# A change to a kernel

A Trainium2 kernel in raw Bass. Each change is traced through the code before it is run; then its result is given, and at the end why.

## The inputs

From the reference program:

~~~python
kernel_name = 'mk_xattn_ffn_d2_seqx_r8_7a8386'
~~~

The reference program's inputs, by name, type and shape:

~~~text
x: float32 [8, 128, 128]
ctx_768: float32 [8, 128, 96]
L0_xattn_Wq: float32 [128, 512]
L0_xattn_Wk: float32 [96, 512]
L0_xattn_Wv: float32 [96, 512]
L0_xattn_Wo: float32 [512, 128]
L0_xattn_bo: float32 [128]
L0_ffn_Wg: float32 [128, 8]
L0_ffn_W1: float32 [8, 128, 256]
L0_ffn_W2: float32 [8, 128, 256]
L0_ffn_W3: float32 [8, 256, 128]
L1_xattn_Wq: float32 [128, 128]
L1_xattn_bq: float32 [128]
L1_xattn_Wk: float32 [96, 128]
L1_xattn_bk: float32 [128]
L1_xattn_Wv: float32 [96, 128]
L1_xattn_bv: float32 [128]
L1_xattn_Wo: float32 [128, 128]
L1_xattn_bo: float32 [128]
L1_ffn_k0: bool [256, 512]
L1_ffn_k1: bool [512, 512]
L1_ffn_k2: bool [512, 128]
L1_ffn_s0: float32 []
L1_ffn_s1: float32 []
L1_ffn_s2: float32 []
~~~

## The kernel

This version passes the check below. Parts that the changes do not touch are left out, as marked.

~~~python
from contextlib import ExitStack
import concourse.bass as bass
from concourse import mybir
F32 = mybir.dt.float32
F32R = mybir.dt.float32r
I32 = mybir.dt.int32
U32 = mybir.dt.uint32
U8 = mybir.dt.uint8
ALU = mybir.AluOpType
ACT = mybir.ActivationFunctionType
X = mybir.AxisListType.X
P = 128
NB = 8
NP = NB // 2
TG = 512
NT = NB * P // TG
C = 128
CK = 96
CK1 = CK + 1
H0, D0 = 8, 64
I0 = H0 * D0
NC0 = I0 // P
E = 8
HID = 256
NH = HID // P
H1, D1 = 16, 8
NG = 4
NS = 4
VW = 32
F1, F2 = 512, 512
EPS = 1e-5
RSQRT_SEED = 0x5F3759DF
def f32(ap):
    return ap.bitcast(F32)
def program(nc, a, out):
    with ExitStack() as ctx:
        def sb(name, shape, dt=F32):
            return ctx.enter_context(nc.sbuf_tensor(name, shape, dt))
        def sem(name):
            return ctx.enter_context(nc.semaphore(name))
# ... lines 41 to 47 left out
        ctxT_hi = sb("ctxT_hi", [CK1, NB * P], F32R)
        ctxT_lo = sb("ctxT_lo", [CK1, NB * P], F32R)
# ... lines 50 to 84 left out
        top = sb("top", [P, NB, 8])
# ... lines 86 to 90 left out
        gs = sb("gs", [P, NB])
# ... lines 92 to 100 left out
        wk1 = sb("wk1", [CK1, C])
        wk1_hi, wk1_lo = wk0_hi, wk0_lo
# ... lines 103 to 110 left out
        row_i = sb("row_i", [P, 1], I32)
        bit_i = sb("bit_i", [P, 3], I32)
        is_lo = sb("is_lo", [P, 3])
        sign = sb("sign", [P, 3])
        part = sb("part", [P, 2, TG], F32R)
        k_st = sb("k_st", [P, NG, NB * P], F32R)
        h_a = sb("h_a", [P, 2, NG, TG], F32R)
# ... lines 118 to 128 left out
        scale = sb("scale", [P, 3])
        scale2 = sb("scale2", [P, 3])
        h_c = sb("h_c", [P, 2, F1 // P, TG], F32R)
        uT = kT0[:, 0:2, :].rearrange("p t (c n) -> p t c n", c=NH)
        silu = kT0[:, 2, :].rearrange("p (c n) -> p c n", c=NH)
        relu = kT0[:, :, :].rearrange("p t (c n) -> p (t c) n", c=2)
        lgT = kT0[0:E, 3, :]
        v1 = v0[:, :, 0:C]
        v_a = qo[:, :, :, :].rearrange("p z a (b h d) -> p (z a b) h d", h=H1, d=VW)
        q_all = h_c[:, :, :, :].rearrange("p s k n -> p (s k n)").rearrange("p (g n) -> p g n", g=NG)
        top_w = probs[:, :, :, :].rearrange("p s h k -> p s (h k)")[:, :, 0:TG].rearrange("p s (g m) -> p s g m", g=NG)
        q_sh = h_a[:, 0, 0:2, :]
        p1T = probsT[:, :, :, :].rearrange("p a (r g) q -> p a r g q", r=2)
        h_b = k_st[:, :, :].rearrange("p (s g) (u n) -> p s (g u) n", s=2, u=2)
        D_ORDER = ([(0, 0, m) for m in range(4)] + [(1, 0, 0), (1, 0, 1), (1, 0, 2), (0, 1, 0), (0, 1, 1), (0, 1, 2),
                    (0, 1, 3), (1, 0, 3)] + [(1, 1, m) for m in range(4)] + [(2, 0, 0), (2, 1, 0)])
# ... lines 145 to 147 left out
        ps = ctx.enter_context(nc.psum_tensor("ps", [P, 8, 512], F32))
        D_POOL = (0, 2, 8)
        D_BANK = (1, 0, 2, 3, 4, 5)
        ND = len(D_BANK)
        def lo_count(n):
            return sum((m in D_POOL) == (n in D_POOL) for m in range(n + 1))
        M0 = 6
        NK1 = 2 * NP
        LN_BANK = ((M0, 5), (4, M0 + 1), (3, M0 + 1), (0, M0 + 1))
        S_BANK, E_BANK, W_BANK = 0, 2, 4
        def q_bank(n):
            return n if n < NG else 5 + 2 * (n % 2)
        def t_bank(b):
            return 5 if b < NB - 1 else M0
        def o_cols(b):
            return (W_BANK, 0) if b < NB - 1 else (M0, P)
# ... lines 164 to 167 left out
        const_ok, zeros_ok, split_w0, split_w1, masks = (sem(n) for n in (
            "const_ok", "zeros_ok", "split_w0", "split_w1", "masks"))
# ... lines 170 to 172 left out
        ln_st, ln_mv, ln_nw, ln_seed, ln_rs, ln_nm, ln_xn, ln_ps, ln_hi, ln_lo = (sem(n) for n in (
            "ln_st", "ln_mv", "ln_nw", "ln_seed", "ln_rs", "ln_nm", "ln_xn", "ln_ps", "ln_hi", "ln_lo"))
        xb0, xb1 = sem("xb0"), sem("xb1")
        a_q_ps, a_qe, a_qo, a_s, a_max, a_exp, a_pt_ps, a_pt_v, a_pt_a, a_o, a_rs, a_norm, a_oT, a_wo, a_x = (
            sem("a_" + n) for n in ("q_ps", "qe", "qo", "s", "max", "exp", "pt_ps", "pt_v", "pt_a", "o", "rs", "norm",
                                    "oT", "wo", "x"))
        g_T, g_lT, g_ps, g_lg, g_top, g_idx, g_f, g_d, g_e, g_s, g_w, g_pick, g_sel, g_ok = (
            sem("g_" + n) for n in ("T", "lT", "ps", "lg", "top", "idx", "f", "d", "e", "s", "w", "pick", "sel", "ok"))
        b_hi, b_lo, b_h, b_g, b_silu, b_u, b_y, b_acc = (
            sem("b_" + n) for n in ("hi", "lo", "h", "g", "silu", "u", "y", "acc"))
        k1_ps, k1_part, k1_st, v1_ps, v1_ok = (sem(n) for n in ("k1_ps", "k1_part", "k1_st", "v1_ps", "v1_ok"))
        c_q_ps, c_part, c_q, c_v, c_s, c_max, c_w, c_qa, c_st, c_exp, c_o, c_ov, c_ovT, c_rs, c_norm, \
            c_oT_ps, c_oT, c_wo, c_x = (
                sem("c_" + n) for n in ("q_ps", "part", "q", "v", "s", "max", "w", "qa", "st", "exp", "o",
                                        "ov", "ovT", "rs", "norm", "oT_ps", "oT", "wo", "x"))
        d_w, d_ps, d_relu_a, d_relu_v, d_yT, d_hi, d_lo, d_lo_p, d_y, d_yT_ps, d_x = (
            sem("d_" + n) for n in ("w", "ps", "relu_a", "relu_v", "yT", "hi", "lo", "lo_p", "y", "yT_ps", "x"))
        A = a
        def stacked(ap):
            return ap[:, :].rearrange("c (h p d) -> c h p d", p=NS, d=D1)
        def repeated(ap):
            return ap[:, :].rearrange("c (h d) -> c h d", d=D1).unsqueeze(2).to_broadcast([ap.shape[0], H1, NS, D1])
        def row(ap, n):
            return ap.rearrange("(o c) -> o c", o=1).to_broadcast([n, ap.shape[0]])
        block = ctx.enter_context(nc.Block())
        @block.sync
        def _(sp):
            sp.dma_start(ctx_sb[:, :, :], A["ctx_768"].rearrange("b t c -> t b c")).then_inc(ld_ctx, 16)
            sp.dma_start(wv0[:, :], A["L0_xattn_Wv"]).then_inc(ld_v0, 16)
            sp.dma_start(x_sb[:, :, :], A["x"].rearrange("b t c -> t b c")).then_inc(ld_x, 16)
            for dst, src in ((wk0, A["L0_xattn_Wk"]), (wq0, A["L0_xattn_Wq"]),
                             (wo0[:, :, :], A["L0_xattn_Wo"].rearrange("(k p) c -> p k c", p=P)),
# ... lines 205 to 211 left out
            for dst, src in ((k0_i[:, :, :], A["L1_ffn_k0"].rearrange("(k p) c -> p k c", p=P)),
# ... lines 213 to 215 left out
                             (scale[:, 2:3], row(A["L1_ffn_s2"], P))):
                sp.dma_start(dst, src).then_inc(ld_d, 16)
            def load_up(e, buf):
                sp.dma_start(w12[:, buf, 0:HID], A["L0_ffn_W1"][bass.ds(e, 1)].rearrange("o p h -> p (o h)")).then_inc(ld_up[buf], 16)
                sp.dma_start(w12[:, buf, HID:2 * HID], A["L0_ffn_W2"][bass.ds(e, 1)].rearrange("o p h -> p (o h)")).then_inc(ld_up[buf], 16)
            def load_down(e, buf):
                sp.dma_start(w3[:, buf, :, :], A["L0_ffn_W3"][bass.ds(e, 1)].rearrange("o (k p) c -> p (o k) c", p=P)).then_inc(ld_down[buf], 16)
            sp.wait_ge(split_w0, 2)
            for buf in range(2):
                load_up(buf, buf)
                load_down(buf, buf)
            with sp.Fori(1, E // 2) as i:
                for buf in range(2):
                    sp.wait_ge(b_lo, i * 2 + (buf - 1))
                    load_up(i * 2 + buf, buf)
                    sp.wait_ge(b_y, i * 4 + (2 * buf - 2))
                    load_down(i * 2 + buf, buf)
            for t in range(NT):
                sp.wait_ge(d_x, t + 1)
                sp.dma_start(out[t * 4:t * 4 + 4].rearrange("b t c -> t b c"),
                             fin[:, t, :].rearrange("p (b c) -> p b c", c=C)).then_inc(stored, 16)
            sp.wait_ge(stored, 16 * NT)
        @block.gpsimd
        def _(pool):
            step = [0]
            def chain(ins):
                step[0] += 1
                ins.then_inc(pool_step, 1)
                pool.wait_ge(pool_step, step[0])
            def ln_root(s, t):
                pool.wait_ge(ln_seed, s)
                bs = slice(4 * t, 4 * t + 4)
                v, y, h, z = ve[:, bs], rs[:, bs], nt[:, bs], nu[:, bs]
                chain(pool.tensor_tensor(h, y, y, ALU.mult))
                chain(pool.tensor_tensor(h, h, v, ALU.mult))
                chain(pool.tensor_scalar(z, h, -10.0 / 3, None, ALU.add))
                chain(pool.tensor_tensor(z, z, h, ALU.mult))
                chain(pool.tensor_scalar(z, z, 5.0, None, ALU.add))
                chain(pool.tensor_tensor(y, z, y, ALU.mult))
                chain(pool.tensor_tensor(h, y, y, ALU.mult))
                chain(pool.tensor_tensor(h, h, v, ALU.mult))
                chain(pool.tensor_scalar(h, h, -0.5 * 0.375 ** 3, 1.5 * 0.375, ALU.mult, ALU.add))
                pool.tensor_tensor(y, h, y, ALU.mult).then_inc(ln_rs, 1)
            def ln_scale(s, t):
                pool.wait_ge(ln_rs, s)
                for b in range(4 * t, 4 * t + 4):
                    pool.tensor_scalar(xn[:, b, :], x_sb[:, b, :], meanvar[:, b, 0:1], rs[:, b:b + 1],
                                       ALU.subtract, ALU.mult).then_inc(ln_xn, 1)
# ... lines 264 to 275 left out
            for w, hi, lo in ((wk0, wk0_hi, wk0_lo), (wq0, wq0_hi, wq0_lo)):
                rows = w.shape[0]
                chain(pool.tensor_copy(hi[0:rows, :], w))
                pool.tensor_tensor(lo[0:rows, :], w, f32(hi[0:rows, :]), ALU.subtract).then_inc(split_w0, 1)
            pool.wait_ge(ld_x, 16)
            for b in range(NB):
                pool.wait_ge(ln_xn, b + 1)
                pool.tensor_tensor(x_sb[:, b, :], x_sb[:, b, :], bo0[:, :], ALU.add).then_inc(xb0, 1)
            pool.wait_ge(ld_w1, 16 * 8)
            def split_repeated(w, hi, lo):
                chain(pool.tensor_copy(stacked(hi), repeated(w)))
                chain(pool.tensor_tensor(stacked(lo), repeated(w), stacked(f32(hi)), ALU.subtract))
                chain(pool.memset(stacked(f32(hi))[:, :, NS - 1, :], 0.0))
                pool.memset(stacked(f32(lo))[:, :, NS - 1, :], 0.0).then_inc(split_w1, 1)
            pool.wait_ge(k0_ps, NC0 * NT)
            split_repeated(wk1, wk1_hi, wk1_lo)
            pool.wait_ge(split_w1, 1)
            chain(pool.memset(stacked(f32(wk1_hi))[CK:CK1, :, NS - 1, 0:1], 1.0))
            pool.memset(f32(ones_r[:, :]), 1.0).then_inc(split_w1, 1)
            pool.memset(f32(bq1_s[:, :]), 0.0).then_inc(split_w1, 1)
            def split_expert(e, buf):
                pool.wait_ge(ld_up[buf], (e - buf) * 16 + 32)
                if not isinstance(e, int) or e >= 2:
                    pool.wait_ge(b_g, e * 4 - 4)
                pool.tensor_tensor(w12_hi[:, buf, :], w12[:, buf, :], zero[:, :].to_broadcast([P, 2 * HID]),
                                   ALU.add).then_inc(b_hi, 1)
                pool.wait_ge(b_hi, e + 1)
                pool.tensor_tensor(w12_lo[:, buf, :], w12[:, buf, :], f32(w12_hi[:, buf, :]), ALU.subtract).then_inc(b_lo, 1)
            split_expert(0, 0)
            split_expert(1, 1)
            pool.wait_ge(ld_d, 16 * 6)
            pool.tensor_scalar(d1_w[:, :, :], k1_u[:, :, :], 2.0, -1.0, ALU.mult, ALU.add).then_inc(d_w, 1)
            pool.tensor_scalar(d2_w[:, :, :], k2_u[:, :, :], 2.0, -1.0, ALU.mult, ALU.add).then_inc(d_w, 1)
            pool.wait_ge(a_q_ps, 2 * NP)
            split_repeated(wq1, wq1_hi, wq1_lo)
            ln_root(1, 0)
            pool.wait_ge(a_wo, NB)
            with pool.Fori(1, E // 2) as i:
                for buf in range(2):
                    split_expert(i * 2 + buf, buf)
            pool.memset(top_w, 0.0).then_inc(zeros_ok, 1)
            chain(pool.memset(qo[:, :, :, :], 0.0))
            chain(pool.memset(v_a[:, :, :, D1:D1 + 1], 1.0))
            pool.wait_ge(v1_ok, NT)
            pool.tensor_copy(v_a[:, :, :, 0:D1], v1.rearrange("p b (h d) -> p b h d", d=D1)).then_inc(c_v, 1)
            for b in range(NB):
                if b == 4:
# ... lines 323 to 337 left out
        def _(pe):
            def keep_clock(n, bank):
                for _ in range(2 * n):
                    pe.matmul(ps[:, bank, 0:P], ones[:, 0:1].to_broadcast([P, P]), ones[:, :], start=True, stop=True)
            def split3(dst, w_hi, w_lo, x_hi, x_lo, start=True, stop=True):
                pe.matmul(dst, w_hi, x_hi, start=start, stop=False)
                pe.matmul(dst, w_hi, x_lo, start=False, stop=False)
                return pe.matmul(dst, w_lo, x_hi, start=False, stop=stop)
            def ln_transposes(s, t):
                for k in range(4):
                    pe.wait_ge(ln_xn, NB * s + 4 * t + k + 1)
                    ins = pe.transpose(ps[:, LN_BANK[s][t], k * P:(k + 1) * P], xn[:, 4 * t + k, :], ident[:, :])
                ins.then_inc(ln_ps, 1)
# ... lines 351 to 365 left out
            def k0_keys(t, k, bank):
                sl = slice(t * TG, (t + 1) * TG)
                split3(ps[:, bank, :], wk0_hi[0:CK, k * P:(k + 1) * P], wk0_lo[0:CK, k * P:(k + 1) * P],
                       ctxT_hi[0:CK, sl], ctxT_lo[0:CK, sl]).then_inc(k0_ps, 1)
# ... lines 370 to 379 left out
            def a_queries(p):
                for m in range(2):
                    for k in (2 * m, 2 * m + 1):
                        ins = split3(ps[:, M0 + m, (k % 2) * 2 * P:(k % 2 + 1) * 2 * P],
                                     wq0_hi[:, k * P:(k + 1) * P], wq0_lo[:, k * P:(k + 1) * P],
                                     xT_hi[:, bass.ds(p * 2 * P, 2 * P)], xT_lo[:, bass.ds(p * 2 * P, 2 * P)])
                    ins.then_inc(a_q_ps, 1)
            def a_scores(p, j):
                for h in range(H0):
                    if j == 0 and h % 4 == 0:
                        pe.wait_ge(a_qe if h == 0 else a_qo, p + 1)
                    rows, k = slice(h % 2 * D0, (h % 2 + 1) * D0), h // 2
                    b = p * 2 + j
                    ins = pe.matmul(ps[:, 2 * j + h % 2, k * P:(k + 1) * P], q0[rows, k, j * P:(j + 1) * P],
                                    kT0[rows, k, b * P:(b + 1) * P], start=True, stop=True)
                ins.then_inc(a_s, 1)
# ... lines 396 to 415 left out
            def a_out(p, j, last):
                bank = (M0 if last else 4) + j
                pe.wait_ge(a_oT, p * 2 + j + 1)
                for k in range(NC0):
                    ins = pe.matmul(ps[:, bank, 0:C], oT[:, j, k * P:(k + 1) * P], wo0[:, k, :],
                                    start=(k == 0), stop=(k == NC0 - 1))
                ins.then_inc(a_wo, 1)
            def a_step(p, first, last):
                if not last:
                    if first:
                        pe.wait_ge(k0_ok_v, 5)
                    a_queries(p + 1)
                    if not first:
                        pe.wait_ge(a_x, p * 2)
                    a_probs_turn(p, 0)
                    a_scores(p + 1, 0)
                else:
                    pe.wait_ge(a_x, p * 2)
                    a_probs_turn(p, 0)
                    for t in range(NT):
                        for b in range(4):
                            bs = (4 * t + b) * P
                            ins = pe.matmul(ps[:, t, b * C:(b + 1) * C], ctxT[:, bs:bs + P], wv1[:, :],
                                            start=True, stop=True)
                        ins.then_inc(v1_ps, 1)
                a_probs_turn(p, 1)
                a_values(p, 0)
                if not last:
                    a_scores(p + 1, 1)
                a_values(p, 1)
                if last:
                    ln_transposes(1, 0)
                a_out(p, 0, last)
                a_out(p, 1, last)
# ... lines 450 to 456 left out
            a_scores(0, 0)
            pe.wait_ge(ln_lo, NT)
            pe.wait_ge(ln_hi, NT)
            k0_keys(1, 1, 5)
            a_scores(0, 1)
            k0_keys(1, 2, M0)
            k0_keys(1, 3, M0 + 1)
            a_step(0, True, False)
            for p in range(1, NP - 1):
                a_step(p, False, False)
            a_step(NP - 1, False, True)
            def k1_keys(i, m):
                for k in range(2):
                    gs, cols = slice((2 * m + k) * P, (2 * m + k + 1) * P), bass.ds(i * 2 * P, 2 * P)
                    ins = split3(ps[:, M0 + m, k * 2 * P:(k + 1) * 2 * P], wk1_hi[:, gs], wk1_lo[:, gs],
                                 ctxT_hi[:, cols], ctxT_lo[:, cols])
                ins.then_inc(k1_ps, 1)
            pe.wait_ge(masks, 4)
            def gate_logits(t):
                split3(ps[0:E, 5 - t, :], wg_hi[:, :], wg_lo[:, :],
                       xT_hi[:, t * TG:(t + 1) * TG], xT_lo[:, t * TG:(t + 1) * TG]).then_inc(g_T, 1)
            def b_hidden(q, buf, t, chunks=range(NH)):
                for c in chunks:
                    v = q * NH + c
                    if not (isinstance(q, int) and q == 0):
                        pe.wait_ge(b_u, v - 1)
                    sl = slice(t * TG, (t + 1) * TG)
                    for half, bank, s in ((0, c, b_h), (HID, 2 + c, b_g)):
                        w = slice(half + c * P, half + (c + 1) * P)
                        split3(ps[:, bank, :], w12_hi[:, buf, w], w12_lo[:, buf, w],
                               xT_hi[:, sl], xT_lo[:, sl]).then_inc(s, 1)
            def b_down(q, slot, buf, i):
                pe.wait_ge(ld_down[buf], i * 16 + 16)
                pe.wait_ge(b_u, q * NH + NH)
                for k in range(4):
                    for c in range(NH):
                        ins = pe.matmul(ps[:, 4 + slot, k * C:(k + 1) * C], uT[:, slot, c, k * P:(k + 1) * P],
                                        w3[:, buf, c, :], start=(c == 0), stop=(c == NH - 1))
                ins.then_inc(b_y, 1)
            pe.wait_ge(ln_lo, 2 + 1)
            pe.wait_ge(b_lo, 1)
            pe.wait_ge(v1_ok, NT)
            b_hidden(0, 0, 0)
            gate_logits(0)
            ln_transposes(1, 1)
            pe.wait_ge(split_w1, 4)
            k1_keys(0, 0)
            keep_clock(3, 4)
            pe.wait_ge(ln_lo, 2 * NT)
            gate_logits(1)
            b_hidden(1, 0, 1, (0,))
            pe.wait_ge(g_lT, NT)
            for b in range(NB):
                ins = pe.transpose(ps[:, 5, b * E:(b + 1) * E], lgT[:, b * P:(b + 1) * P], ident[0:E, 0:E])
            ins.then_inc(g_ps, 1)
            b_hidden(1, 0, 1, (1,))
            def b_pair(i, last):
                b_down(i * 4, 0, 0, i)
                pe.wait_ge(b_lo, i * 2 + 2)
                b_hidden(i * 4 + 2, 1, 0)
                b_down(i * 4 + 1, 1, 0, i)
                b_hidden(i * 4 + 3, 1, 1)
                k1_keys(i, 1)
                b_down(i * 4 + 2, 0, 1, i)
                pe.wait_ge(b_lo, i * 2 + 3)
                b_hidden(i * 4 + 4, 0, 0)
                b_down(i * 4 + 3, 1, 1, i)
                if last:
                    pe.wait_ge(b_lo, E)
                    b_hidden(i * 4 + 5, 1, 0)
                else:
                    b_hidden(i * 4 + 5, 0, 1)
                k1_keys(i + 1, 0)
            with pe.Fori(0, NP - 2) as i:
                b_pair(i, False)
            b_pair(NP - 2, True)
            q = 2 * E - 4
            b_down(q, 0, 0, NP - 1)
            b_hidden(q + 2, 0, 1)
            b_down(q + 1, 1, 1, NP - 1)
            b_hidden(q + 3, 1, 1)
            b_down(q + 2, 0, 0, NP - 1)
            b_down(q + 3, 1, 1, NP - 1)
            keep_clock(3, M0 + 1)
            ln_transposes(2, 0)
            k1_keys(NP - 1, 1)
            keep_clock(4, M0)
            def c_queries(n):
                g, t = n % NG, n // NG
                bank = q_bank(n)
                pe.wait_ge(ln_lo, 2 * NT + t + 1)
                pe.wait_ge(ln_hi, 2 * NT + t + 1)
                if n >= NG + 2:
                    pe.wait_ge(c_q, n - 1)
                gs, sl = slice(g * P, (g + 1) * P), slice(t * TG, (t + 1) * TG)
                split3(ps[:, bank, :], wq1_hi[:, gs], wq1_lo[:, gs], xT_hi[:, sl], xT_lo[:, sl], stop=False)
                pe.matmul(ps[:, bank, :], bq1_s[:, gs], ones_r[:, :], start=False, stop=True).then_inc(c_q_ps, 1)
            def c_scores(b, a):
                if a == 0 and b in (0, 4):
# ... lines 556 to 704 left out
        def _(act):
            def table(function):
                act.activation(warm[:, :], zero[:, :], function)
            def ln_hi_copy(s, t):
                act.wait_ge(ln_ps, NT * s + t + 1)
                sl = slice(t * TG, (t + 1) * TG)
                act.activation(xT_hi[:, sl], ps[:, LN_BANK[s][t], :], ACT.Copy).then_inc(ln_hi, 1)
# ... lines 712 to 727 left out
            def a_query_copy(n):
                act.wait_ge(a_q_ps, n + 2)
                act.activation(q0[:, 2:4, :], ps[:, M0 + 1, :].rearrange("p (k t) -> p k t", k=2), ACT.Copy,
                               scale=D0 ** -0.5).then_inc(a_qo, 1)
            def a_exp_heads(p, j):
                act.wait_ge(a_max, p * 2 + j + 1)
                for h in range(H0):
                    ins = act.activation(probs[:, j, h, :], ps[:, 2 * j + h % 2, (h // 2) * P:(h // 2 + 1) * P], ACT.Exp,
                                         bias=negmax[:, j, h:h + 1], scale=1.0, accum_out=sums[:, j, h:h + 1])
                ins.then_inc(a_exp, 1)
            def a_oT_copy(p, j):
                act.wait_ge(a_o, p * 2 + j + 1)
                act.activation(oT[:, j, :], ps[:, M0 + j, :], ACT.Copy).then_inc(a_oT, 1)
            def a_probsT_copy(p, j):
                act.wait_ge(a_pt_ps, p * 2 + j + 1)
                for m in range(j, 2):
                    act.activation(probsT[:, j, 4 * m:4 * m + 4, :].rearrange("p h k -> p (h k)"), ps[:, 4 + m, :],
                                   ACT.Copy).then_inc(a_pt_a, 1)
            def a_step(p, last):
                if not last:
                    a_query_copy(p * 2 + 2)
                a_probsT_copy(p, 0)
                a_probsT_copy(p, 1)
                if not last:
                    a_exp_heads(p + 1, 0)
                a_oT_copy(p, 0)
                a_oT_copy(p, 1)
                if last:
                    for k in range(NT):
                        act.wait_ge(v1_ps, k + 1)
                        act.activation(v1[:, 4 * k:4 * k + 4, :], ps[:, k, :].rearrange("p (b c) -> p b c", c=C),
                                       ACT.Copy).then_inc(v1_ok, 1)
                    ln_hi_copy(1, 0)
                else:
                    a_exp_heads(p + 1, 1)
# ... lines 763 to 771 left out
            def b_silu_step(q):
                for c in range(NH):
                    v = q * NH + c
                    act.wait_ge(b_h, v + 1)
                    if not (isinstance(q, int) and q == 0):
                        act.wait_ge(b_u, v - 1)
                    act.activation(silu[:, c, :], ps[:, c, :], ACT.Silu).then_inc(b_silu, 1)
            def k1_signed(i, m):
                act.wait_ge(k1_ps, i * 2 + (m + 1))
                act.activation(part[:, m, :], ps[:, M0 + m, :], ACT.Copy, scale=sign[:, 1:2]).then_inc(k1_part, 1)
            def gate_copy(t):
                act.wait_ge(g_T, t + 1)
                act.activation(lgT[:, t * TG:(t + 1) * TG], ps[0:E, 5 - t, :], ACT.Copy).then_inc(g_lT, 1)
            b_silu_step(0)
            ln_hi_copy(1, 1)
            gate_copy(0)
            gate_copy(1)
            b_silu_step(1)
            act.wait_ge(masks, 10)
            k1_signed(0, 0)
            act.wait_ge(g_d, 1)
            act.activation(gw[:, 1, :], gd[:, :], ACT.Sigmoid).then_inc(g_w, 1)
            table(ACT.Silu)
            with act.Fori(0, NP - 1) as i:
                b_silu_step(i * 4 + 2)
                b_silu_step(i * 4 + 3)
                k1_signed(i, 1)
                b_silu_step(i * 4 + 4)
                b_silu_step(i * 4 + 5)
                k1_signed(i + 1, 0)
            b_silu_step(2 * E - 2)
            b_silu_step(2 * E - 1)
            table(ACT.Exp)
            def c_query_signed(n):
                act.wait_ge(c_q_ps, n + 1)
                if n >= 2:
                    act.wait_ge(c_q, n - 1)
                else:
                    act.wait_ge(k1_st, NK1 - 1 + n)
                act.activation(part[:, n % 2, :], ps[:, q_bank(n), :], ACT.Copy,
                               scale=sign[:, 0:1]).then_inc(c_part, 1)
            ln_hi_copy(2, 0)
            k1_signed(NP - 1, 1)
            for n in range(NG):
                c_query_signed(n)
            def c_exp_half(b, a):
                act.wait_ge(c_st, 2 * b + a + 1)
                act.activation(p1T[:, a, :, :, :].rearrange("p r g q -> p r (g q)"), ps[:, E_BANK:E_BANK + 2, :], ACT.Exp,
                               scale=D1 ** -0.5).then_inc(c_exp, 1)
            def c_tail(b, stage):
                if stage == 0:
                    act.wait_ge(c_o, 2 * b + 2)
                    act.activation(ov[:, :], ps[:, M0 + b % 2, :], ACT.Copy).then_inc(c_ov, 1)
                else:
                    act.wait_ge(c_oT_ps, b + 1)
                    act.activation(o1T[:, :], ps[:, t_bank(b), 0:P], ACT.Copy).then_inc(c_oT, 1)
# ... lines 828 to 877 left out
        def _(dve):
            nwt = [0]
            def ln_stats(b):
                dve.bn_stats(stats[:, b:b + 1, :].rearrange("p o s -> p (o s)") if isinstance(b, int) else
                             stats[:, bass.ds(b, 1), :].rearrange("p o s -> p (o s)"),
                             x_sb[:, b, :] if isinstance(b, int) else
                             x_sb[:, bass.ds(b, 1), :].rearrange("p o c -> p (o c)")).then_inc(ln_st, 1)
            def newton(ins):
                nwt[0] += 1
                ins.then_inc(ln_nw, 1)
                dve.wait_ge(ln_nw, nwt[0])
            def ln_moments(s, t):
                for b in range(4 * t, 4 * t + 4):
                    dve.wait_ge(ln_st, NB * s + b + 1)
                    dve.bn_aggr(meanvar[:, b, :], stats[:, b, :]).then_inc(ln_mv, 1)
            def ln_guess(s, t):
                bs = slice(4 * t, 4 * t + 4)
                ln_moments(s, t)
                dve.wait_ge(ln_mv, NB * s + 4 * t + 4)
                newton(dve.tensor_scalar(ve[:, bs], meanvar[:, bs, 1], EPS, None, ALU.add))
                newton(dve.tensor_scalar(nt[:, bs].bitcast(I32), ve[:, bs].bitcast(I32), 1, None, ALU.logical_shift_right))
                ins = dve.tensor_scalar(rs[:, bs].bitcast(I32), nt[:, bs].bitcast(I32), -1.0, float(RSQRT_SEED), ALU.mult, ALU.add)
                return ins
            def ln_seed_pool(s, t):
                ln_guess(s, t).then_inc(ln_seed, 1)
            def ln_root(s, t):
                bs = slice(4 * t, 4 * t + 4)
                newton(ln_guess(s, t))
                newton(dve.tensor_tensor(nt[:, bs], rs[:, bs], rs[:, bs], ALU.mult))
                newton(dve.tensor_tensor(nu[:, bs], nt[:, bs], ve[:, bs], ALU.mult))
                newton(dve.scalar_tensor_tensor(nt[:, bs], nu[:, bs], -10.0 / 3, nu[:, bs], ALU.add, ALU.mult))
                newton(dve.scalar_tensor_tensor(rs[:, bs], nt[:, bs], 5.0, rs[:, bs], ALU.add, ALU.mult))
                newton(dve.tensor_tensor(nt[:, bs], rs[:, bs], rs[:, bs], ALU.mult))
                newton(dve.scalar_tensor_tensor(nu[:, bs], nt[:, bs], -0.5 * 0.375 ** 3, ve[:, bs], ALU.mult, ALU.mult))
                newton(dve.scalar_tensor_tensor(rs[:, bs], nu[:, bs], 1.5 * 0.375, rs[:, bs], ALU.add, ALU.mult))
            def ln_scale(t):
                for b in range(4 * t, 4 * t + 4):
                    dve.tensor_scalar(xn[:, b, :], x_sb[:, b, :], meanvar[:, b, 0:1], rs[:, b:b + 1],
                                      ALU.subtract, ALU.mult).then_inc(ln_xn, 1)
            def ln_low(s, t):
                dve.wait_ge(ln_hi, NT * s + t + 1)
                sl = slice(t * TG, (t + 1) * TG)
                dve.tensor_tensor(xT_lo[:, sl], ps[:, LN_BANK[s][t], :], f32(xT_hi[:, sl]), ALU.subtract).then_inc(ln_lo, 1)
# ... lines 921 to 931 left out
            def k0_copy(t, k, bank):
                dve.wait_ge(k0_ps, NC0 * t + k + 1)
                dve.tensor_copy(kT0[:, k, t * TG:(t + 1) * TG], ps[:, bank, :]).then_inc(k0_ok_v, 1)
# ... lines 935 to 937 left out
            def small_weights():
                dve.wait_ge(ld_d, 16 * 6)
                dve.tensor_tensor(d0_w[:, :], k0_u[:, 0, :], k0_u[:, 1, :], ALU.subtract).then_inc(d_w, 1)
                dve.tensor_scalar(scale2[:, :], scale[:, :], 2.0, None, ALU.mult).then_inc(masks, 1)
                dve.wait_ge(masks, 1)
                dve.tensor_scalar(scale2[:, 0:1], scale2[:, 0:1], 2.0, None, ALU.mult).then_inc(masks, 1)
                dve.wait_ge(ld_w0, 16 * 5)
                dve.tensor_copy(wg_hi[:, :], wg[:, :]).then_inc(masks, 1)
                dve.wait_ge(masks, 3)
                dve.tensor_tensor(wg_lo[:, :], wg[:, :], f32(wg_hi[:, :]), ALU.subtract).then_inc(masks, 1)
            def stack_masks():
                dve.wait_ge(const_ok, 4)
                dve.tensor_scalar(bit_i[:, 0:1], row_i[:, :], 4, 1, ALU.logical_shift_right, ALU.bitwise_and).then_inc(masks, 1)
                dve.tensor_scalar(bit_i[:, 1:2], row_i[:, :], 3, 3, ALU.logical_shift_right, ALU.bitwise_and).then_inc(masks, 1)
                dve.tensor_scalar(bit_i[:, 2:3], row_i[:, :], 0, 1, ALU.logical_shift_right, ALU.bitwise_and).then_inc(masks, 1)
                dve.wait_ge(masks, 7)
                dve.tensor_copy(is_lo[:, :], bit_i[:, :]).then_inc(masks, 1)
                dve.wait_ge(masks, 8)
                dve.tensor_scalar(is_lo[:, 1:2], is_lo[:, 1:2], 1.0, None, ALU.is_equal).then_inc(masks, 1)
                dve.wait_ge(masks, 9)
                dve.tensor_scalar(sign[:, :], is_lo[:, :], -2.0, 1.0, ALU.mult, ALU.add).then_inc(masks, 1)
                dve.wait_ge(masks, 10)
                dve.wait_ge(ld_w1, 16 * 8)
                dve.tensor_scalar(bq1_r[:, :], bq1[:, :], sign[0:2, 2:3], None, ALU.mult).then_inc(masks, 1)
                dve.wait_ge(masks, 11)
                dve.scalar_tensor_tensor(bq1_p[:, :], bq1[:, :], is_lo[0:2, 2:3], f32(bq1_r[:, :]), ALU.mult, ALU.add).then_inc(masks, 1)
                dve.wait_ge(masks, 12)
                dve.wait_ge(split_w1, 4)
                dve.tensor_copy(stacked(bq1_s[0:2, :])[:, :, 0:NS - 1, :], repeated(bq1_p)[:, :, 0:NS - 1, :]).then_inc(masks, 1)
            def a_query_copy(n):
                dve.wait_ge(a_q_ps, n + 1)
                dve.tensor_scalar(q0[:, 0:2, :], ps[:, M0, :].rearrange("p (k t) -> p k t", k=2), D0 ** -0.5, None,
                                  ALU.mult).then_inc(a_qe, 1)
            def a_rowmax(p, j):
                dve.wait_ge(a_s, p * 2 + j + 1)
                dve.tensor_reduce(negmax[:, j, :].rearrange("p (h a) -> p a h", a=2),
                                  ps[:, 2 * j:2 * j + 2, :].rearrange("p a (h k) -> p a h k", k=P),
                                  X, ALU.max, negate=True).then_inc(a_max, 1)
            def a_probsT_copy(p):
                dve.wait_ge(a_pt_ps, p * 2 + 2)
                dve.tensor_copy(probsT[:, 1, 0:4, :].rearrange("p h k -> p (h k)"), ps[:, 4, :]).then_inc(a_pt_v, 1)
            def a_normalise(p, j):
                dve.wait_ge(a_exp, p * 2 + j + 1)
                dve.reciprocal(rsum[:, j, :], sums[:, j, :]).then_inc(a_rs, 1)
                dve.wait_ge(a_rs, p * 2 + j + 1)
                dve.tensor_tensor(probs[:, j, :, :], probs[:, j, :, :],
                                  rsum[:, j, :].unsqueeze(2).to_broadcast([P, H0, P]), ALU.mult).then_inc(a_norm, 1)
            def a_residual(p, j, last):
                dve.wait_ge(a_wo, p * 2 + j + 1)
                xs = x_sb[:, bass.ds(p * 2 + j, 1), :].rearrange("p o c -> p (o c)")
                dve.tensor_tensor(xs, ps[:, (M0 if last else 4) + j, 0:C], xs, ALU.add).then_inc(a_x, 1)
            def a_step(p, first, last):
                if not last:
                    a_query_copy(p * 2 + 2)
                if last:
                    ln_seed_pool(1, 0)
                a_normalise(p, 1)
                if not last:
                    a_rowmax(p + 1, 0)
                    a_probsT_copy(p)
                if not first:
                    for j in range(2):
                        dve.wait_ge(a_x, p * 2 + (j - 1))
                        ln_stats(p * 2 + (j - 2))
                if last:
                    a_probsT_copy(p)
                    dve.wait_ge(ln_rs, 1)
                    ln_scale(0)
                else:
                    a_rowmax(p + 1, 1)
                    a_normalise(p + 1, 0)
                a_residual(p, 0, last)
                if last:
                    ln_low(1, 0)
                a_residual(p, 1, last)
# ... lines 1013 to 1032 left out
            def b_gate(q, slot):
                for c in range(NH):
                    v = q * NH + c
                    dve.wait_ge(b_silu, v + 1)
                    dve.wait_ge(b_g, v + 1)
                    dve.tensor_tensor(uT[:, slot, c, :], ps[:, 2 + c, :], silu[:, c, :], ALU.mult).then_inc(b_u, 1)
            def b_add(q, slot, e, t, before):
                dve.wait_ge(b_y, q + 1)
                dve.wait_ge(b_acc, before)
                for k in range(4):
                    b = 4 * t + k
                    ins = dve.scalar_tensor_tensor(x_sb[:, b, :], ps[:, 4 + slot, k * C:(k + 1) * C],
                                                   comb[:, bass.ds(e, 1), b:b + 1].rearrange("p o b -> p (o b)"),
                                                   x_sb[:, b, :], ALU.mult, ALU.add)
                ins.then_inc(b_acc, 1)
            def k1_stack(i, m):
                dve.wait_ge(k1_part, i * 2 + (m + 1))
                dve.scalar_tensor_tensor(k_st[:, 2 * m:2 * m + 2, bass.ds(i * 2 * P, 2 * P)],
                                         ps[:, M0 + m, :].rearrange("p (g n) -> p g n", g=2), is_lo[:, 1:2],
                                         f32(part[:, m, :]).rearrange("p (g n) -> p g n", g=2),
                                         ALU.mult, ALU.add).then_inc(k1_st, 1)
            b_gate(0, 0)
            stack_masks()
            dve.wait_ge(g_ps, 1)
            dve.tensor_copy(lg[:, :, :].rearrange("p b e -> p (b e)"), ps[:, 5, 0:NB * E]).then_inc(g_lg, 1)
            dve.wait_ge(g_lg, 1)
            for b in range(NB):
                dve.max(top[:, b, :], lg[:, b, :]).then_inc(g_top, 1)
            for b in range(NB):
                dve.wait_ge(g_top, b + 1)
                dve.max_index(topi[:, b, :], top[:, b, :], lg[:, b, :]).then_inc(g_idx, 1)
            dve.wait_ge(g_top, NB)
            dve.tensor_tensor(gd[:, :], top[:, :, 1], top[:, :, 0], ALU.subtract).then_inc(g_d, 1)
            dve.wait_ge(g_idx, NB)
            dve.tensor_copy(topf[:, :, :], topi[:, :, :]).then_inc(g_f, 1)
# ... lines 1068 to 1072 left out
            for k in range(2):
                dve.tensor_tensor(pick[:, k, :, :], iota_e[:, :, :], topf[:, :, k:k + 1].to_broadcast([P, NB, E]),
                                  ALU.is_equal).then_inc(g_pick, 1)
            for k in range(2):
                dve.wait_ge(g_pick, k + 1)
                dve.tensor_tensor(picked[:, k, :, :], pick[:, k, :, :], gw[:, k, :].unsqueeze(2).to_broadcast([P, NB, E]),
                                  ALU.mult).then_inc(g_sel, 1)
            dve.wait_ge(g_sel, 2)
            for t in range(NT):
                bs = slice(4 * t, 4 * t + 4)
                dve.tensor_tensor(comb[:, :, bs].rearrange("p e b -> p b e"), picked[:, 0, bs, :], picked[:, 1, bs, :],
                                  ALU.add).then_inc(b_acc, 1)
            k1_stack(0, 0)
            with dve.Fori(0, NP - 1) as i:
                q, e = i * 4, i * 2
                b_add(q, 0, e, 0, q + 1)
                b_gate(q + 2, 0)
                b_add(q + 1, 1, e, 1, q + 2)
                b_gate(q + 3, 1)
                k1_stack(i, 1)
                b_add(q + 2, 0, e + 1, 0, q + 3)
                b_gate(q + 4, 0)
                b_add(q + 3, 1, e + 1, 1, q + 4)
                b_gate(q + 5, 1)
                k1_stack(i + 1, 0)
            q = 2 * E - 4
            b_add(q, 0, E - 2, 0, q + 1)
            b_gate(q + 2, 0)
            b_add(q + 1, 1, E - 1, 0, q + 3)
            dve.wait_ge(b_acc, q + 4)
            for b in range(4):
                ln_stats(b)
            b_gate(q + 3, 1)
            ln_root(2, 0)
            b_add(q + 2, 0, E - 2, 1, q + 3)
            ln_scale(0)
            b_add(q + 3, 1, E - 1, 1, q + 5)
            ln_low(2, 0)
            k1_stack(NP - 1, 1)
            dve.wait_ge(b_acc, q + 6)
            for b in range(4, NB):
                ln_stats(b)
            def c_query_stack(n):
                g, t = n % NG, n // NG
                dve.wait_ge(c_part, n + 1)
                dve.scalar_tensor_tensor(q_all[:, g, t * TG:(t + 1) * TG], ps[:, q_bank(n), :],
                                         is_lo[:, 0:1], f32(part[:, n % 2, :]), ALU.mult, ALU.add).then_inc(c_q, 1)
            ln_seed_pool(2, 1)
            def c_top(b, a):
                dve.wait_ge(c_s, 2 * b + a + 1)
                top = top_w[:, b % 2, :, :].rearrange("p g (r m) -> p r g m", r=4)[:, 2 * a:2 * a + 2, :, 3 * D1]
                dve.tensor_reduce(top, ps[:, S_BANK:S_BANK + 2, :].rearrange("p r (g k) -> p r g k", g=NG), X, ALU.max,
                                  negate=True).then_inc(c_max, 1)
            def c_shift(b):
                dve.wait_ge(c_w, b + 1)
                dve.tensor_tensor(q_sh[:, b % 2, :].rearrange("p (g q) -> p g q", g=NG),
                                  ps[:, W_BANK, :].rearrange("p (g q) -> p g q", g=NG),
                                  f32(q_all[:, :, b * P:(b + 1) * P]), ALU.add).then_inc(c_qa, 1)
            def c_normalise(b):
                dve.wait_ge(c_ovT, b + 1)
# ... lines 1133 to 1140 left out
            def c_residual(b):
                dve.wait_ge(c_wo, b + 1)
                ob, oc = o_cols(b)
                dve.tensor_tensor(x_sb[:, b, :], ps[:, ob, oc:oc + C], x_sb[:, b, :], ALU.add).then_inc(c_x, 1)
                dve.wait_ge(c_x, b + 1)
                ln_stats(b)
# ... lines 1147 to 1170 left out
            def d_whole(n):
                dve.wait_ge(d_hi, n + 1)
                if n >= ND + 4:
                    dve.wait_ge(d_lo, lo_count(n - ND))
                layer = D_ORDER[n][0]
                dve.tensor_scalar(relu[:, n % ND, :], ps[:, D_BANK[n % ND], :], scale2[:, layer:layer + 1], 0.0,
                                  ALU.mult, ALU.max).then_inc(d_relu_v, 1)
            def d_low(n):
                layer, t, m = D_ORDER[n]
                h = h_at[layer, t]
                dve.wait_ge(d_hi, n + 1)
                dve.wait_ge(d_relu_a if n % 2 == 0 else d_relu_v, n // 2 + 1)
                dve.tensor_tensor(h[:, 1, m, :], relu[:, n % ND, :], f32(h[:, 0, m, :]), ALU.subtract).then_inc(d_lo, 1)
# ... lines 1184 to 1211 left out
_INS = ['x', 'ctx_768', 'L0_xattn_Wq', 'L0_xattn_Wk', 'L0_xattn_Wv', 'L0_xattn_Wo', 'L0_xattn_bo', 'L0_ffn_Wg',
# ... lines 1213 to 1215 left out
def kernel(**inputs):
# ... lines 1217 to 1222 left out
    for name in _INS:
# ... lines 1224 to 1228 left out
        args[name] = nc.dram_tensor(f"in_{name}", v.shape, _mybir.dt.from_np(v.dtype), kind="ExternalInput").ap()
    shape = inputs['x'].shape
    out = nc.dram_tensor("out_0", shape, _mybir.dt.float32, kind="ExternalOutput").ap()
# ... lines 1232 to 1235 left out
~~~

## The check

Each version is built for the chip and then run in the instruction-level simulator with its race detector on. The run must end, and the outputs must be finite and agree with the reference within bounds. A version can fail by a data race, a semaphore race, a deadlock, NaN or inf, wrong values, a read of memory that it has not written, or a refusal by the build. The simulator fills memory that was never written with NaN and refuses most reads of bytes that still belong to an earlier tile.

## Change 1, to the kernel above

~~~diff
--- before.py
+++ after.py
@@ -135,6 +135,7 @@
         lgT = kT0[0:E, 3, :]
         v1 = v0[:, :, 0:C]
         v_a = qo[:, :, :, :].rearrange("p z a (b h d) -> p (z a b) h d", h=H1, d=VW)
+        k1_hi, k1_lo = (h_a[:, 0, 2 * i:2 * i + 2, :].rearrange("p k n -> p (k n)") for i in range(2))
         q_all = h_c[:, :, :, :].rearrange("p s k n -> p (s k n)").rearrange("p (g n) -> p g n", g=NG)
         top_w = probs[:, :, :, :].rearrange("p s h k -> p s (h k)")[:, :, 0:TG].rearrange("p s (g m) -> p s g m", g=NG)
         q_sh = h_a[:, 0, 0:2, :]
@@ -152,7 +153,7 @@
         def lo_count(n):
             return sum((m in D_POOL) == (n in D_POOL) for m in range(n + 1))
         M0 = 6
-        NK1 = 2 * NP
+        NK1 = 16 * NG * 3
         LN_BANK = ((M0, 5), (4, M0 + 1), (3, M0 + 1), (0, M0 + 1))
         S_BANK, E_BANK, W_BANK = 0, 2, 4
         def q_bank(n):
@@ -180,7 +181,8 @@
             sem("g_" + n) for n in ("T", "lT", "ps", "lg", "top", "idx", "f", "d", "e", "s", "w", "pick", "sel", "ok"))
         b_hi, b_lo, b_h, b_g, b_silu, b_u, b_y, b_acc = (
             sem("b_" + n) for n in ("hi", "lo", "h", "g", "silu", "u", "y", "acc"))
-        k1_ps, k1_part, k1_st, v1_ps, v1_ok = (sem(n) for n in ("k1_ps", "k1_part", "k1_st", "v1_ps", "v1_ok"))
+        k1_ps, k1_h, k1_l, k1_fill, k1_st, v1_ps, v1_ok = (
+            sem(n) for n in ("k1_ps", "k1_h", "k1_l", "k1_fill", "k1_st", "v1_ps", "v1_ok"))
         c_q_ps, c_part, c_q, c_v, c_s, c_max, c_w, c_qa, c_st, c_exp, c_o, c_ov, c_ovT, c_rs, c_norm, \
             c_oT_ps, c_oT, c_wo, c_x = (
                 sem("c_" + n) for n in ("q_ps", "part", "q", "v", "s", "max", "w", "qa", "st", "exp", "o",
@@ -189,7 +191,7 @@
             sem("d_" + n) for n in ("w", "ps", "relu_a", "relu_v", "yT", "hi", "lo", "lo_p", "y", "yT_ps", "x"))
         A = a
         def stacked(ap):
-            return ap[:, :].rearrange("c (h p d) -> c h p d", p=NS, d=D1)
+            return ap[:, :].rearrange("c (h d p) -> c h p d", p=NS, d=D1)
         def repeated(ap):
             return ap[:, :].rearrange("c (h d) -> c h d", d=D1).unsqueeze(2).to_broadcast([ap.shape[0], H1, NS, D1])
         def row(ap, n):
@@ -224,6 +226,12 @@
             for buf in range(2):
                 load_up(buf, buf)
                 load_down(buf, buf)
+            sp.wait_ge(k1_fill, 1)
+            sp.wait_ge(k1_h, NT)
+            sp.wait_ge(k1_l, NT)
+            for g in range(NG):
+                for p, made in ((0, k1_hi), (1, k1_lo), (2, k1_hi)):
+                    sp.dma_start(f32(k_st[p::NS, g, :]), f32(made[32 * g:32 * g + 32, :])).then_inc(k1_st, 16)
             with sp.Fori(1, E // 2) as i:
                 for buf in range(2):
                     sp.wait_ge(b_lo, i * 2 + (buf - 1))
@@ -288,9 +296,9 @@
                 chain(pool.memset(stacked(f32(hi))[:, :, NS - 1, :], 0.0))
                 pool.memset(stacked(f32(lo))[:, :, NS - 1, :], 0.0).then_inc(split_w1, 1)
             pool.wait_ge(k0_ps, NC0 * NT)
-            split_repeated(wk1, wk1_hi, wk1_lo)
+            chain(pool.tensor_copy(wk1_hi[:, 0:C], wk1[:, :]))
+            pool.tensor_tensor(wk1_lo[:, 0:C], wk1[:, :], f32(wk1_hi[:, 0:C]), ALU.subtract).then_inc(split_w1, 1)
             pool.wait_ge(split_w1, 1)
-            chain(pool.memset(stacked(f32(wk1_hi))[CK:CK1, :, NS - 1, 0:1], 1.0))
             pool.memset(f32(ones_r[:, :]), 1.0).then_inc(split_w1, 1)
             pool.memset(f32(bq1_s[:, :]), 0.0).then_inc(split_w1, 1)
             def split_expert(e, buf):
@@ -310,6 +318,9 @@
             split_repeated(wq1, wq1_hi, wq1_lo)
             ln_root(1, 0)
             pool.wait_ge(a_wo, NB)
+            pool.wait_ge(masks, 9)
+            pool.tensor_copy(k_st[:, :, :].rearrange("p g n -> p (g n)"),
+                             is_lo[:, 1:2].to_broadcast([P, NG * NB * P])).then_inc(k1_fill, 1)
             with pool.Fori(1, E // 2) as i:
                 for buf in range(2):
                     split_expert(i * 2 + buf, buf)
@@ -465,12 +476,9 @@
             for p in range(1, NP - 1):
                 a_step(p, False, False)
             a_step(NP - 1, False, True)
-            def k1_keys(i, m):
-                for k in range(2):
-                    gs, cols = slice((2 * m + k) * P, (2 * m + k + 1) * P), bass.ds(i * 2 * P, 2 * P)
-                    ins = split3(ps[:, M0 + m, k * 2 * P:(k + 1) * 2 * P], wk1_hi[:, gs], wk1_lo[:, gs],
-                                 ctxT_hi[:, cols], ctxT_lo[:, cols])
-                ins.then_inc(k1_ps, 1)
+            def k1_keys(t):
+                sl = slice(t * TG, (t + 1) * TG)
+                split3(ps[:, M0 + t, :], wk1_hi[:, 0:C], wk1_lo[:, 0:C], ctxT_hi[:, sl], ctxT_lo[:, sl]).then_inc(k1_ps, 1)
             pe.wait_ge(masks, 4)
             def gate_logits(t):
                 split3(ps[0:E, 5 - t, :], wg_hi[:, :], wg_lo[:, :],
@@ -500,7 +508,8 @@
             gate_logits(0)
             ln_transposes(1, 1)
             pe.wait_ge(split_w1, 4)
-            k1_keys(0, 0)
+            for t in range(NT):
+                k1_keys(t)
             keep_clock(3, 4)
             pe.wait_ge(ln_lo, 2 * NT)
             gate_logits(1)
@@ -516,7 +525,6 @@
                 b_hidden(i * 4 + 2, 1, 0)
                 b_down(i * 4 + 1, 1, 0, i)
                 b_hidden(i * 4 + 3, 1, 1)
-                k1_keys(i, 1)
                 b_down(i * 4 + 2, 0, 1, i)
                 pe.wait_ge(b_lo, i * 2 + 3)
                 b_hidden(i * 4 + 4, 0, 0)
@@ -526,7 +534,6 @@
                     b_hidden(i * 4 + 5, 1, 0)
                 else:
                     b_hidden(i * 4 + 5, 0, 1)
-                k1_keys(i + 1, 0)
             with pe.Fori(0, NP - 2) as i:
                 b_pair(i, False)
             b_pair(NP - 2, True)
@@ -539,7 +546,7 @@
             b_down(q + 3, 1, 1, NP - 1)
             keep_clock(3, M0 + 1)
             ln_transposes(2, 0)
-            k1_keys(NP - 1, 1)
+            keep_clock(3, M0)
             keep_clock(4, M0)
             def c_queries(n):
                 g, t = n % NG, n // NG
@@ -776,9 +783,9 @@
                     if not (isinstance(q, int) and q == 0):
                         act.wait_ge(b_u, v - 1)
                     act.activation(silu[:, c, :], ps[:, c, :], ACT.Silu).then_inc(b_silu, 1)
-            def k1_signed(i, m):
-                act.wait_ge(k1_ps, i * 2 + (m + 1))
-                act.activation(part[:, m, :], ps[:, M0 + m, :], ACT.Copy, scale=sign[:, 1:2]).then_inc(k1_part, 1)
+            def k1_high(t):
+                act.wait_ge(k1_ps, t + 1)
+                act.activation(k1_hi[:, t * TG:(t + 1) * TG], ps[:, M0 + t, :], ACT.Copy).then_inc(k1_h, 1)
             def gate_copy(t):
                 act.wait_ge(g_T, t + 1)
                 act.activation(lgT[:, t * TG:(t + 1) * TG], ps[0:E, 5 - t, :], ACT.Copy).then_inc(g_lT, 1)
@@ -787,18 +794,16 @@
             gate_copy(0)
             gate_copy(1)
             b_silu_step(1)
-            act.wait_ge(masks, 10)
-            k1_signed(0, 0)
+            for t in range(NT):
+                k1_high(t)
             act.wait_ge(g_d, 1)
             act.activation(gw[:, 1, :], gd[:, :], ACT.Sigmoid).then_inc(g_w, 1)
             table(ACT.Silu)
             with act.Fori(0, NP - 1) as i:
                 b_silu_step(i * 4 + 2)
                 b_silu_step(i * 4 + 3)
-                k1_signed(i, 1)
                 b_silu_step(i * 4 + 4)
                 b_silu_step(i * 4 + 5)
-                k1_signed(i + 1, 0)
             b_silu_step(2 * E - 2)
             b_silu_step(2 * E - 1)
             table(ACT.Exp)
@@ -806,12 +811,11 @@
                 act.wait_ge(c_q_ps, n + 1)
                 if n >= 2:
                     act.wait_ge(c_q, n - 1)
-                else:
-                    act.wait_ge(k1_st, NK1 - 1 + n)
+                elif n == 0:
+                    act.wait_ge(masks, 10)
                 act.activation(part[:, n % 2, :], ps[:, q_bank(n), :], ACT.Copy,
                                scale=sign[:, 0:1]).then_inc(c_part, 1)
             ln_hi_copy(2, 0)
-            k1_signed(NP - 1, 1)
             for n in range(NG):
                 c_query_signed(n)
             def c_exp_half(b, a):
@@ -947,13 +951,13 @@
                 dve.tensor_tensor(wg_lo[:, :], wg[:, :], f32(wg_hi[:, :]), ALU.subtract).then_inc(masks, 1)
             def stack_masks():
                 dve.wait_ge(const_ok, 4)
-                dve.tensor_scalar(bit_i[:, 0:1], row_i[:, :], 4, 1, ALU.logical_shift_right, ALU.bitwise_and).then_inc(masks, 1)
-                dve.tensor_scalar(bit_i[:, 1:2], row_i[:, :], 3, 3, ALU.logical_shift_right, ALU.bitwise_and).then_inc(masks, 1)
+                dve.tensor_scalar(bit_i[:, 0:1], row_i[:, :], 1, 1, ALU.logical_shift_right, ALU.bitwise_and).then_inc(masks, 1)
+                dve.tensor_scalar(bit_i[:, 1:2], row_i[:, :], 0, 31, ALU.logical_shift_right, ALU.bitwise_and).then_inc(masks, 1)
                 dve.tensor_scalar(bit_i[:, 2:3], row_i[:, :], 0, 1, ALU.logical_shift_right, ALU.bitwise_and).then_inc(masks, 1)
                 dve.wait_ge(masks, 7)
                 dve.tensor_copy(is_lo[:, :], bit_i[:, :]).then_inc(masks, 1)
                 dve.wait_ge(masks, 8)
-                dve.tensor_scalar(is_lo[:, 1:2], is_lo[:, 1:2], 1.0, None, ALU.is_equal).then_inc(masks, 1)
+                dve.tensor_scalar(is_lo[:, 1:2], is_lo[:, 1:2], float(NS - 1), None, ALU.is_equal).then_inc(masks, 1)
                 dve.wait_ge(masks, 9)
                 dve.tensor_scalar(sign[:, :], is_lo[:, :], -2.0, 1.0, ALU.mult, ALU.add).then_inc(masks, 1)
                 dve.wait_ge(masks, 10)
@@ -1045,12 +1049,10 @@
                                                    comb[:, bass.ds(e, 1), b:b + 1].rearrange("p o b -> p (o b)"),
                                                    x_sb[:, b, :], ALU.mult, ALU.add)
                 ins.then_inc(b_acc, 1)
-            def k1_stack(i, m):
-                dve.wait_ge(k1_part, i * 2 + (m + 1))
-                dve.scalar_tensor_tensor(k_st[:, 2 * m:2 * m + 2, bass.ds(i * 2 * P, 2 * P)],
-                                         ps[:, M0 + m, :].rearrange("p (g n) -> p g n", g=2), is_lo[:, 1:2],
-                                         f32(part[:, m, :]).rearrange("p (g n) -> p g n", g=2),
-                                         ALU.mult, ALU.add).then_inc(k1_st, 1)
+            def k1_low(t):
+                dve.wait_ge(k1_h, t + 1)
+                sl = slice(t * TG, (t + 1) * TG)
+                dve.tensor_tensor(k1_lo[:, sl], ps[:, M0 + t, :], f32(k1_hi[:, sl]), ALU.subtract).then_inc(k1_l, 1)
             b_gate(0, 0)
             stack_masks()
             dve.wait_ge(g_ps, 1)
@@ -1082,19 +1084,18 @@
                 bs = slice(4 * t, 4 * t + 4)
                 dve.tensor_tensor(comb[:, :, bs].rearrange("p e b -> p b e"), picked[:, 0, bs, :], picked[:, 1, bs, :],
                                   ALU.add).then_inc(b_acc, 1)
-            k1_stack(0, 0)
+            for t in range(NT):
+                k1_low(t)
             with dve.Fori(0, NP - 1) as i:
                 q, e = i * 4, i * 2
                 b_add(q, 0, e, 0, q + 1)
                 b_gate(q + 2, 0)
                 b_add(q + 1, 1, e, 1, q + 2)
                 b_gate(q + 3, 1)
-                k1_stack(i, 1)
                 b_add(q + 2, 0, e + 1, 0, q + 3)
                 b_gate(q + 4, 0)
                 b_add(q + 3, 1, e + 1, 1, q + 4)
                 b_gate(q + 5, 1)
-                k1_stack(i + 1, 0)
             q = 2 * E - 4
             b_add(q, 0, E - 2, 0, q + 1)
             b_gate(q + 2, 0)
@@ -1108,7 +1109,6 @@
             ln_scale(0)
             b_add(q + 3, 1, E - 1, 1, q + 5)
             ln_low(2, 0)
-            k1_stack(NP - 1, 1)
             dve.wait_ge(b_acc, q + 6)
             for b in range(4, NB):
                 ln_stats(b)
@@ -1120,7 +1120,7 @@
             ln_seed_pool(2, 1)
             def c_top(b, a):
                 dve.wait_ge(c_s, 2 * b + a + 1)
-                top = top_w[:, b % 2, :, :].rearrange("p g (r m) -> p r g m", r=4)[:, 2 * a:2 * a + 2, :, 3 * D1]
+                top = top_w[:, b % 2, :, :].rearrange("p g (r m) -> p r g m", r=4)[:, 2 * a:2 * a + 2, :, NS - 1]
                 dve.tensor_reduce(top, ps[:, S_BANK:S_BANK + 2, :].rearrange("p r (g k) -> p r g k", g=NG), X, ALU.max,
                                   negate=True).then_inc(c_max, 1)
             def c_shift(b):
~~~

### Trace

1. The diff in order.
   - Views `k1_hi` and `k1_lo` are added over `h_a[:, 0, 0:2]` and `h_a[:, 0, 2:4]`, each [128, 1024].
   - `NK1` goes from 8 to 16·4·3 = 192.
   - Semaphores `k1_h`, `k1_l` and `k1_fill` replace `k1_part`.
   - `stacked` changes its column order from (h p d) to (h d p).
   - SP gains three waits and 12 DMAs into `k_st`, ahead of its `Fori`.
   - Pool splits `wk1` unrepeated into columns 0:128, drops the 1.0 memset, and fills `k_st` from `is_lo[:, 1:2]`.
   - PE: `k1_keys(t)` writes bank `M0 + t`. Both calls come early, the later ones are removed, and one becomes `keep_clock(3, M0)`.
   - ACT: `k1_high(t)` replaces `k1_signed`; the `k1_st` wait of `c_query_signed` becomes `masks` 10 at n == 0.
   - DVE: mask bits change, `k1_low(t)` replaces `k1_stack`, and the top column goes from 24 to `NS - 1` = 3.

2. Layout: do the row roles still agree? A row inside a group is 32·h + 4·d + p. The query mask is now `(row >> 1) & 1`, which is 1 for p = 2, 3. So queries are high for p = 0, 1 and low for p = 2. The DMAs place keys high, low, high at p = 0, 1, 2, giving hh, hl and lh. The old bit 4 and the old `== 1` test gave the same products. The ones row was p = 3, d = 0. `(row & 31) == 3` selects exactly that row in each head, and column 3 of each 32 receives the negated maximum. The other p = 3 rows are zero. The layout closes.

3. Group rows: `wk1` columns are (h d), so output partitions 32g to 32g+31 hold heads 4g to 4g+3. The target `k_st[p::NS, g, :]` names partitions p, p+4, ..., which is 32 of them, with 1024 floats each. The partition step sits in dim 0. The Trainium skill warns about later DMA dims that step partitions, and this pattern has none. Source and target are both viewed as F32, so there is no cast on the SP queue. The operands agree in shape.

4. Pool operands: `wk1_hi[:, 0:C]` takes `wk1[:, :]`, [97, 128]. The previous split already used all 97 rows of both. `chain` waits for the copy before the subtraction reads it. `split_w1` still goes 1 (wk1), 2, 3 (memsets), 4 (wq1), so the PE wait of 4 is met before Pool reaches `a_wo`. The fill is an SBUF-to-SBUF copy of [128, 4096] with a broadcast source, and Pool touches no PSUM.

5. Mask counts: does `pool.wait_ge(masks, 9)` cover `is_lo[:, 1:2]`? `small_weights` brings 4, the three bits bring 7, the copy 8 and the `is_equal` 9. The DVE waits at 7 and 8 force that order, so 9 means the column is final. `sign` is the tenth, and `c_query_signed(0)` waits for 10. This closes.

6. Can the new waits form a cycle?
   - Pool waits for `masks` 9, which needs DVE past `b_gate(0, 0)`. That needs `b_hidden(0, 0, 0)`, whose `b_lo` 1 comes from `split_expert(0, 0)`, earlier on Pool.
   - SP waits for `k1_fill` 1, `k1_h` 2 and `k1_l` 2. ACT reaches `k1_high` after `b_silu_step(1)`, which needs `b_hidden(1, 0, 1, ...)` on expert 0 and `b_u` 1 and 2 from `b_gate(0, 0)`. None of these needs an SP load from the loop.
   - DVE reaches `k1_low` after the gate arithmetic, part of which is left out.
   
   The printed lines show no cycle.

7. `k_st` ordering: the fill increments `k1_fill`, and SP waits for 1 before the first DMA, so strided rows land after the fill. The 12 DMAs write disjoint (p, g) rows and add 12·16 = 192 = `NK1`. A wait for the full 192 is met only when all have landed. The consumer's wait is in `c_scores` or another left-out part.

8. `part`: the removed `k1_st` wait in `c_query_signed` guarded slots 0 and 1 against `k1_stack` reads. `k1_stack` is gone, and for n ≥ 2 `c_q` n−1 still guards reuse. This closes.

9. PSUM banks of the keys. The old early call was `k1_keys(0, 0)`, bank 6 only. The new loop gives `k1_keys(0)` bank 6 and `k1_keys(1)` bank 7. What else holds bank 7 then? `LN_BANK = ((M0, 5), (4, M0 + 1), ...)`, so `LN_BANK[1][1]` is 7. The PE order is:
   - `ln_transposes(1, 1)`, writing four 128-column blocks over all of bank 7;
   - `pe.wait_ge(split_w1, 4)`;
   - `k1_keys(0)`, then `k1_keys(1)`, whose first matmul has `start=True` over `ps[:, 7, :]`;
   - `keep_clock(3, 4)`, and only then `pe.wait_ge(ln_lo, 2 * NT)`.

10. Who reads the transposes in bank 7? ACT does `ln_hi_copy(1, 1)`: wait for `ln_ps` 4, then read `ps[:, 7, :]` into `xT_hi[:, 512:1024]`. `ln_low(1, 1)` is the DVE reader by its definition: wait for `ln_hi` 4, then read the same bank. Its call is in left-out lines, but `ln_lo` 4 depends on it. Does anything make PE wait for either reader before `k1_keys(1)`? `split_w1` 4 is a Pool increment for `wq1` weights, made before the layer-1 transposes, and says nothing about these reads. The earlier `ln_lo` wait was for 3, the t = 0 half in bank 4. The wait for 4 comes after the write.

11. Could some indirect order save it? `k1_keys(0)` has three matmuls and no semaphore wait inside `split3`. PE therefore passes from transposes to bank 7 again with only its own queue order. That orders PE writes with each other, not with ACT's read. ACT's read starts only after the transposes, so it is concurrent with the key matmuls. The Trainium skill's PSUM page says that a TensorE write and a ScalarE or VectorE access in one bank and quadrant at once is a collision with no arbitration. Delay cannot order them either: if ACT is late, it copies key data into `xT_hi`.

12. Bank 6: `a_residual` of the last step read it before, and the old `k1_keys(0, 0)` also wrote it there. DVE does `a_residual(p, 0, last)` before `ln_low(1, 0)`, which gives `ln_lo` 3. The added transposes wait for `ln_xn` 13 to 16, which follow `x_sb` statistics. Part of that chain is left out and no change touches it.

13. Later uses: `keep_clock(3, M0 + 1)` and `ln_transposes(2, 0)` (bank 3) come after the whole expert loop. `k1_low` is earlier on DVE than every `b_add`, but b_down does not name `k1_l`; its `b_u` waits on later `b_gate` calls follow `k1_low` in the DVE program. `h_a` is rewritten by `c_shift`, whose `c_w` source is left out.

14. Weighing: layout, masks, counts and deadlock close. The unordered reuse of bank 7 at `k1_keys(1)` holds on every schedule, since no semaphore links the LN readers to that write. It occurs before any output is produced, so a race detector should meet it ahead of any wrong value. The forecast is a data race between the PE write of bank 7 and the ACT and DVE reads of the layer-1 second-half transposes.

Verdict before the run: it fails with a data race (chance of passing: 4 in 100).

### Result

The version failed with a data race.

~~~text
PsumBankConflict: PSUM bank conflict (core 0): Activation READ(ps) and the earlier PE WRITE(ps) both use PSUM bank 7, partitions 0-31, and nothing orders them: the earlier instruction is PE instruction #373 and engine Activation is only synchronized with PE instructions through #367.
Prior Instruction I-816 :  PE Matmult out=[dt.float32@ps_set+3584:[[4096, 128], [1, 512]]] in=[dt.float32r@ctxT_hi_set+512:[[1024, 97], [1, 512]], dt.float32r@wk0_lo_set:[[512, 97], [1, 128]]] start_tensor_calc=False stop_tensor_calc=True tile_size=(128, 128) tile_position=(0, 0)  update:S[k1_ps]++1
Current Instruction I-2191 : ACT Activation wait:S[ln_ps]>=4 out=[dt.float32r@xT_hi_set+512:[[1024, 128], [1, 512]]] in=[dt.float32@ps_set+3584:[[4096, 128], [1, 512]], 0, 1, 0] func=ActivationFunctionType.Copy  update:S[ln_hi]++1
~~~

## Trying a fix

Steps 9 to 11 found this. PE #373 (I-816), the last matmul of `k1_keys(1)`, writes bank 7; Activation I-2191 is `ln_hi_copy(1, 1)`, synchronized with PE only through #367. A repair must make `k1_keys(1)` wait for `ln_lo` 4, which also covers `ln_hi` 4.

~~~diff
--- before.py
+++ after.py
@@ -509,8 +509,8 @@
             ln_transposes(1, 1)
             pe.wait_ge(split_w1, 4)
-            for t in range(NT):
-                k1_keys(t)
+            k1_keys(0)
             keep_clock(3, 4)
             pe.wait_ge(ln_lo, 2 * NT)
+            k1_keys(1)
             gate_logits(1)
             b_hidden(1, 0, 1, (0,))
~~~

The existing wait for `ln_lo` 4 now precedes the bank 7 write, and `ln_low` itself waits for `ln_hi` 4, so both readers are done. Neither reader needs `k1_ps`, so no cycle is added, and `k1_ps` still reaches 2 before the expert loop. The remaining risk is a second fault in left-out lines: an earlier user of `h_a`, or the consumer's wait on `k1_st`. The printed parts are consistent, so passing is more likely than not. Chance of passing: 77 in 100.

The patched version passed the check.

The pass confirms that the `ln_lo` 4 wait, now ahead of `k1_keys(1)`, closes the race; the patched version was not run on a chip. This is a cure. It gives up issuing `k1_keys(1)` directly behind `k1_keys(0)`, ahead of the bank 7 readers and of `keep_clock(3, 4)`. `k1_keys(1)` could also stand after `gate_logits(1)`. The try's "must" is too strict: a bank with no pending reader, with `k1_high` and `k1_low` reading it there, would remove the conflict too. The forecast left its doubts on `h_a` and `k1_st` to left-out lines.

## Why change 1 failed

The deciding rule is that accesses by two engines to one bank and quadrant must be ordered by semaphores, directly or through a chain. It is in the Trainium skill's PSUM page and in the message.

In the first kernel `k1_keys(0, 0)` touched only bank 6, and the bank 7 calls, `k1_keys(i, 1)` in `b_pair` and `k1_keys(NP - 1, 1)` after the expert loop, came after the `ln_lo` wait.

On a chip. A chip is exposed too: an overlap in time is a collision without arbitration, and a late ACT would copy keys into `xT_hi`.

The trace in hindsight. Steps 9 to 11 decided it, and they hold.

Step 12 is false in "The added transposes": `ln_transposes(1, 1)` already stands in the first kernel; its `ln_xn` counts 13 to 16 are right.

Step 13 is too broad in "its `b_u` waits on later `b_gate` calls follow `k1_low`" if it is read of every `b_down`: the first `b_down` waits for `b_u` 2, supplied by `b_gate(0, 0)`, which precedes `k1_low`. Only from `b_down` of q = 2 (`b_u` 6) does the supplying gate follow it.

Steps 6, 7, 10, 12 and 13 leaned partly on left-out lines. The patched version's pass settles, for the simulator only, the doubts on deadlock, the `k_st` consumer and the reuse of `h_a` and bank 6.

To carry over. When a change issues a matmul into a PSUM bank earlier than before, list the pending ScalarE and VectorE accesses to that bank in the quadrants the matmul writes, and find PE waits before that matmul that cover all of them, directly or through a chain; a wait on weight preparation made before those accesses does not cover them.
